# FitzHugh–Nagumo RK4 scan with tanh coupling, then top-two mixture-of-experts feed-forward

A Trainium2 kernel in raw Bass, and a series of changes to it. Each change is traced through the code, then its result is given.

The kernel integrates 128 time steps of four Runge-Kutta stages each, grouped into 16 blocks of 32 stages. In every stage the scalar engine forms `th_hi`, `th` and `square`, the tensor engine multiplies by the coupling matrix into `coup_ps`, and the vector engine builds the next state. Eight clipped states of a block collect in `q_trace`. While block `b` is scanned, the same engines and GpSimd run the feed-forward of block `b - 1` in fixed stage slots: a router, 17 tiles of up matmuls, SiLU, gate weights spread through `route_ps` into `comb_s`, and down matmuls summed in `down_ps`. All order between engines comes from semaphores whose counts grow over the whole run, and the sync queue stores each finished block.

## The inputs

The reference program's inputs, by name, type and shape:

~~~text
x: float32 [16, 128, 256]
cond_2048: float32 [16, 256]
L0_cond_coupling: float32 [256, 256]
L0_cond_bias: float32 [256]
L0_ffn_W_router: float32 [8, 256]
L0_ffn_W_sgate: float32 [1, 256]
L0_ffn_Ws_gate_up: float32 [256, 1408]
L0_ffn_Ws_down: float32 [704, 256]
L0_ffn_We_gate_up: float32 [8, 256, 352]
L0_ffn_We_down: float32 [8, 176, 256]
~~~

## The kernel

This version passes the check below.

~~~python
import math
import numpy as np
from contextlib import ExitStack
import concourse.bass as bass
from concourse import mybir
F32 = mybir.dt.float32
F16 = mybir.dt.float16
BF16 = mybir.dt.bfloat16
U32 = mybir.dt.uint32
ALU = mybir.AluOpType
ACT = mybir.ActivationFunctionType
AX = mybir.AxisListType
P = 128
B, T, N = 16, 128, 256
KC = N // P
CB = KC * B
STEPS = 8
BLOCKS = T // STEPS
TOK = STEPS * B
STAGES = 4 * STEPS
E, I_MOE, I_SH = 8, 176, 704
F = E * I_MOE + I_SH
TILES = -(-F // P)
FP = TILES * P
GROUP = 4
GROUPS = -(-TILES // GROUP)
DT, EPSILON, ALPHA, BETA, CLAMP = 0.01, 0.08, 0.7, 0.8, 20.0
C = [0.5 * DT, 0.5 * DT, DT, DT / 6.0]
SHIFT = ALPHA / BETA
A1 = C[0] * EPSILON
PB = A1 * BETA
PG = A1 * C[0]
W3 = 11184811 / 2.0 ** 25
W1 = 1.0 - 2.0 * W3
P_IN_Q = [1.0 - PB, 2.0 * (1.0 - PB + PB ** 2), (1.0 - 2.0 * PB + 2.0 * PB ** 2 - 2.0 * PB ** 3) / 3.0]
P_NEXT = 1.0 - PB / 3.0 * (6.0 - 6.0 * PB + 4.0 * PB ** 2 - 2.0 * PB ** 3)
Q_NEXT = [PG / 3.0 * x for x in (1.0 - 2.0 * PB + 2.0 * PB ** 2 - 2.0 * PB ** 3, 2.0 - 2.0 * PB + 2.0 * PB ** 2,
                                 2.0 - 2.0 * PB, 1.0)]
R2_Q1 = 1.0 - PG
R3_Q1 = 1.0 + 2.0 * PB * PG
R3_Q2 = -2.0 * PG
R4_Q1 = -W3 - 2.0 * PB ** 2 * PG / 3.0
R4_Q2 = W3 + 2.0 * PB * PG / 3.0
R4_Q3 = 2.0 * W3 - 2.0 * PG / 3.0
assert np.float32(R3_Q1) == 1.0
SQUARE = [math.sqrt(c / 3.0) for c in C]
LINEAR = [C[0] + 1.0, C[1], C[2], C[3] + W1]
P_LOW, P_HIGH = C[0] * (-CLAMP - SHIFT), C[0] * (CLAMP - SHIFT)
UP_AT = [st for st in range(3, 25) if st % 4 != 2]
SILU_AT = [s + 1 for s in UP_AT]
HIDE_AT = [s + 2 for s in UP_AT]
SPREAD_AT = [12, 15, 19, 23, 27]
COPY_AT = [SPREAD_AT[j // GROUP] + 1 + (j % GROUP) // 2 for j in range(TILES)]
WEIGH_AT = list(range(13, 30))
DOWN_AT = [14, 18, 18, 22, 22, 25, 26, 26, 27, 27, 28, 28, 29, 29, 30, 30, 31]
assert len(UP_AT) == len(DOWN_AT) == len(WEIGH_AT) == TILES and len(SPREAD_AT) == GROUPS
assert all(w >= max(s, c) and d > w for w, s, c, d in zip(WEIGH_AT, HIDE_AT, COPY_AT, DOWN_AT))
WARM = [6, 10, 11] + [max(0, 13 - 12 * UP_AT.count(st) - 8 * DOWN_AT.count(st) - 5 * SPREAD_AT.count(st))
                      for st in range(3, STAGES)]
DRIVES = (C[0], C[2], C[3])
ROUTE_OPS = 7
ROUTE_AT = {1: (0, 1), 2: (2,), 4: (3,), 5: (4,), 6: (5,), 7: (6,)}
FINISH_AT = [2, 3]
def program(nc, x, cond, coupling, bias, w_up, w_down, w_route, identity, spread, iota, e_base, out):
    ctx = ExitStack()
    with ctx:
        def sb(name, shape, dt=F32):
            return ctx.enter_context(nc.sbuf_tensor(name, shape, dt))
        def pb(name):
            return ctx.enter_context(nc.psum_tensor(name, [P, 512], F32))
        def sem(name):
            return ctx.enter_context(nc.semaphore(name))
        xs = sb("xs", [P, T, KC, B])
        cf = sb("cf", [P, KC, N])
        bias_s = sb("bias_s", [P, KC])
        wf = sb("wf", [P, KC, 2, F])
        wd = sb("wd", [P, TILES, N])
        wr = sb("wr", [P, KC, E + 1])
        ident = sb("ident", [P, P])
        ident_b = sb("ident_b", [P, P], BF16)
        sel = sb("sel", [96, FP], BF16)
        iota_s = sb("iota_s", [P, E])
        e_s = sb("e_s", [P, E])
        ones = sb("ones", [P, P])
        c16 = sb("c16", [P, 2, KC, N], F16)
        w16 = sb("w16", [P, 2, KC, 2, FP], F16)
        drive = sb("drive", [P, T, 3, KC, B])
        bias_c = sb("bias_c", [P, 3, KC])
        most = sb("most", [P, 2])
        most1 = sb("most1", [1, 2])
        ebits = sb("ebits", [P, 2], U32)
        scale = sb("scale", [P, 2])
        unscale = sb("unscale", [P, 2])
        c_un = sb("c_un", [P, 4])
        q_trace = sb("q_trace", [P, KC, STEPS, B])
        q_raw = sb("q_raw", [P, KC, B])
        q_in = [None] + [sb(f"q{k}", [P, KC, B]) for k in (2, 3, 4)]
        p_first = sb("p_first", [P, KC, B])
        p_now = sb("p_now", [P, KC, B])
        p_sum = sb("p_sum", [P, KC, B])
        th_hi = sb("th_hi", [P, KC, B], F16)
        th_lo = sb("th_lo", [P, KC, B], F16)
        th = sb("th", [P, KC, B])
        square = sb("square", [P, KC, B])
        cubic = sb("cubic", [P, KC, B])
        force = sb("force", [P, KC, B])
        p_factor = sb("p_factor", [P, 4, KC * B])
        p_part = sb("p_part", [P, 4, KC * B])
        rest = [sb(f"rest{k}", [P, KC, B]) for k in (1, 2, 3, 4)]
        base = sb("base", [P, 3, KC * B])
        base3 = sb("base3", [P, KC, B])
        base4 = sb("base4", [P, KC, B])
        base42 = sb("base42", [P, KC, B])
        q_hi = sb("q_hi", [P, KC, TOK], F16)
        q_lo = sb("q_lo", [P, KC, TOK], F16)
        logit = sb("logit", [P, E + 1])
        top = sb("top", [P, 1])
        shifted = sb("shifted", [P, E])
        expo = sb("expo", [P, E])
        best = sb("best", [P, 8])
        which = sb("which", [P, 8], U32)
        which_f = sb("which_f", [P, 2])
        total = sb("total", [P, 1])
        share = sb("share", [P, 1])
        prob = sb("prob", [P, 2])
        first = sb("first", [P, E])
        second = sb("second", [P, E])
        gate_t = sb("gate_t", [P, 1])
        comb = sb("comb", [P, E + 1])
        comb_r = sb("comb_r", [P, E + 1])
        comb3 = sb("comb3", [P, 3, 32], BF16)
        comb_t = sb("comb_t", [96, TOK], BF16)
        comb_s = sb("comb_s", [P, TILES, TOK])
        act_s = sb("act_s", [P, 4, TOK])
        hidden = sb("hidden", [P, TILES, TOK])
        out_s = sb("out_s", [P, KC, TOK])
        coup_ps = pb("coup_ps")
        route_ps = pb("route_ps")
        up_ps = [pb(f"up_ps{i}") for i in range(4)]
        down_ps = pb("down_ps")
        warm_ps = pb("warm_ps")
        comb_tp = route_ps[0:96, 64:128].bitcast(BF16)
        in_core = sem("in_core")
        in_const = sem("in_const")
        in_x = sem("in_x")
        in_w = sem("in_w")
        in_wd = sem("in_wd")
        setup_v = sem("setup_v")
        setup_t = sem("setup_t")
        setup_a = sem("setup_a")
        zeroed = sem("zeroed")
        q_ready = sem("q_ready")
        q_clipped = sem("q_clipped")
        hi_ready = sem("hi_ready")
        tanh_ready = sem("tanh_ready")
        squared = sem("squared")
        lo_ready = sem("lo_ready")
        coupled = sem("coupled")
        cubed = sem("cubed")
        forced = sem("forced")
        rested = sem("rested")
        p_summed = sem("p_summed")
        p_clipped = sem("p_clipped")
        rest1_ready = sem("rest1_ready")
        p_parted = sem("p_parted")
        based = sem("based")
        based_q = sem("based_q")
        parted = sem("parted")
        q_split = sem("q_split")
        logits_ready = sem("logits_ready")
        routed = sem("routed")
        exp_ready = sem("exp_ready")
        gate_ready = sem("gate_ready")
        prob_ready = sem("prob_ready")
        turned = sem("turned")
        turned_copied = sem("turned_copied")
        spread_ready = sem("spread_ready")
        comb_copied = sem("comb_copied")
        up_ready = sem("up_ready")
        silu_ready = sem("silu_ready")
        hidden_ready = sem("hidden_ready")
        weighed = sem("weighed")
        down_ready = sem("down_ready")
        out_ready = sem("out_ready")
        stored = sem("stored")
        SETUP_V = 21
        PARTS = 6
        BASE_Q = 3
        block = ctx.enter_context(nc.Block())
        def q0_of(i):
            return q_trace[:, :, (i - 1) % STEPS, :]
        def blocks(block_of):
            for b in range(BLOCKS):
                block_of(b, b - 1 if b else None)
        @block.sync
        def _(sync):
            sync.dma_start(cf[:], coupling).then_inc(in_core, 16)
            sync.dma_start(q_trace[:, :, STEPS - 1, :], cond).then_inc(in_core, 16)
            sync.dma_start(q_raw[:], cond).then_inc(in_core, 16)
            sync.dma_start(p_first[:], cond).then_inc(in_core, 16)
            sync.dma_start(bias_s[:], bias).then_inc(in_core, 16)
            sync.dma_start(ident[:], identity).then_inc(in_const, 16)
            sync.dma_start(xs[:], x).then_inc(in_x, 16)
            sync.dma_start(wf[:], w_up).then_inc(in_w, 16)
            sync.dma_start(wr[:], w_route).then_inc(in_const, 16)
            sync.dma_start(sel[:], spread).then_inc(in_const, 16)
            sync.dma_start(iota_s[:], iota).then_inc(in_const, 16)
            sync.dma_start(e_s[:], e_base).then_inc(in_const, 16)
            sync.dma_start(wd[:, 0:TILES - 1, :], w_down[0:(TILES - 1) * P, :].rearrange(
                "(j p) n -> p j n", p=P)).then_inc(in_wd, 16)
            sync.dma_start(wd[0:F % P, TILES - 1, :], w_down[(TILES - 1) * P:F, :]).then_inc(in_wd, 16)
            def store(f):
                sync.wait_ge(out_ready, KC * (f + 1))
                sync.dma_start(out[:, :, bass.ts(f, TOK)], out_s[:]).then_inc(stored, 16)
            for f in range(BLOCKS):
                store(f)
            sync.wait_ge(stored, 16 * BLOCKS)
        @block.scalar
        def _(act):
            act.wait_ge(zeroed, 1)
            nc.scalar.activation(gate_t[:], gate_t[:], ACT.Silu)
            act.wait_ge(in_core, 5 * 16)
            for d, c in enumerate(DRIVES):
                nc.scalar.activation(bias_c[:, d, :], bias_s[:], ACT.Copy, bias=-c * SHIFT, scale=c
                                     ).then_inc(setup_a, 1)
            act.wait_ge(setup_a, 3)
            act.wait_ge(in_x, 16)
            for m in range(KC):
                for d, c in enumerate(DRIVES):
                    nc.scalar.activation(drive[:, :, d, m, :], xs[:, :, m, :], ACT.Identity,
                                         bias=bias_c[:, d, m:m + 1], scale=c).then_inc(setup_a, 1)
            def tanh(b, st):
                if st % 4:
                    q = q_in[st % 4]
                else:
                    q = q_raw
                if isinstance(b, int) and b == 0 and st == 0:
                    act.wait_ge(in_core, 5 * 16)
                else:
                    act.wait_ge(q_ready, b * STAGES + st)
                nc.scalar.activation(th_hi[:], q[:], ACT.Tanh).then_inc(hi_ready, 1)
                nc.scalar.activation(th[:], q[:], ACT.Tanh).then_inc(tanh_ready, 1)
                if st % 4 == 0:
                    t = (b * STAGES + st) // 4
                    if t:
                        act.wait_ge(q_clipped, t)
                    q = q0_of(st // 4)
                else:
                    q = q[:]
                nc.scalar.activation(square[:], q, ACT.Square, scale=SQUARE[st % 4]).then_inc(squared, 1)
            def ffn(f, st):
                if st == 0:
                    act.wait_ge(q_clipped, (f + 1) * STEPS)
                    if not (isinstance(f, int) and f == 0):
                        act.wait_ge(up_ready, f * TILES)
                    nc.scalar.copy(q_hi[:], q_trace[:].rearrange("p m t b -> p m (t b)")).then_inc(q_split, 1)
                if st == 2:
                    act.wait_ge(routed, f * ROUTE_OPS + 1)
                    nc.scalar.activation(gate_t[:], logit[:, E:E + 1], ACT.Tanh, scale=0.5).then_inc(gate_ready, 1)
                if st == 5:
                    act.wait_ge(routed, f * ROUTE_OPS + 5)
                    nc.scalar.mul(prob[:], best[:, 0:2], share[:, 0:1]).then_inc(prob_ready, 1)
                if st in (8, 9):
                    act.wait_ge(parted, f * PARTS + (2, 4)[st - 8])
                    if st == 8:
                        nc.scalar.copy(comb3[:, 0, 0:E + 1], comb[:]).then_inc(parted, 1)
                    else:
                        nc.scalar.copy(comb3[:, 1, 0:E + 1], comb_r[:]).then_inc(parted, 1)
                if st == SPREAD_AT[0] - 1:
                    act.wait_ge(turned, f + 1)
                    nc.scalar.copy(comb_t[:], comb_tp).then_inc(turned_copied, 1)
                for j in range(TILES):
                    if SILU_AT[j] == st:
                        act.wait_ge(up_ready, f * TILES + j + 1)
                        if not (isinstance(f, int) and f * TILES + j < 4):
                            act.wait_ge(hidden_ready, f * TILES + j - 3)
                        nc.scalar.activation(act_s[:, j % 4, :], up_ps[j % 4][:, 0:TOK], ACT.Silu,
                                             scale=unscale[:, 1:2]).then_inc(silu_ready, 1)
                    if COPY_AT[j] == st:
                        act.wait_ge(spread_ready, f * GROUPS + j // GROUP + 1)
                        if not (isinstance(f, int) and f == 0):
                            act.wait_ge(weighed, f * TILES + j - TILES + 1)
                        nc.scalar.copy(comb_s[:, j, :], route_ps[:, (j % GROUP) * TOK:(j % GROUP + 1) * TOK]
                                       ).then_inc(comb_copied, 1)
            def one_block(b, f):
                for st in range(STAGES):
                    tanh(b, st)
                    if f is not None:
                        if isinstance(f, int) and st == 0:
                            act.wait_ge(setup_v, SETUP_V)
                        ffn(f, st)
            blocks(one_block)
            for st in range(STAGES):
                ffn(BLOCKS - 1, st)
        @block.tensor
        def _(pe):
            def largest(n, col):
                pe.wait_ge(setup_v, n)
                nc.tensor.matmul(route_ps[0:1, 0:P], most[:, col:col + 1], ident[:], start=True,
                                 stop=True).then_inc(setup_t, 1)
                pe.wait_ge(setup_v, n + 1)
                nc.tensor.matmul(route_ps[:, 0:1], ones[0:1, :], most1[0:1, col:col + 1], start=True,
                                 stop=True).then_inc(setup_t, 1)
            pe.wait_ge(in_const, 5 * 16)
            largest(1, 0)
            largest(10, 1)
            def couple(b, st):
                pe.wait_ge(hi_ready, b * STAGES + st + 1)
                if isinstance(b, int) and b == 0 and st == 0:
                    pe.wait_ge(setup_v, 9)
                for part in range(2):
                    for m in range(KC):
                        for k in range(KC):
                            nc.tensor.matmul(coup_ps[:, m * B:(m + 1) * B], c16[:, part, k, m * P:(m + 1) * P],
                                             th_hi[:, k, :], start=part == m == k == 0, stop=False,
                                             skip_group_check=True)
                pe.wait_ge(lo_ready, b * STAGES + st + 1)
                for m in range(KC):
                    for k in range(KC):
                        last = nc.tensor.matmul(coup_ps[:, m * B:(m + 1) * B], c16[:, 0, k, m * P:(m + 1) * P],
                                                th_lo[:, k, :], start=False, stop=True, skip_group_check=True)
                last.then_inc(coupled, 1)
            def ffn(f, st):
                first_block = isinstance(f, int) and f == 0
                if st == 0:
                    pe.wait_ge(q_clipped, (f + 1) * STEPS)
                    if not first_block:
                        pe.wait_ge(comb_copied, f * TILES)
                    for k in range(KC):
                        last = nc.tensor.matmul(route_ps[:, 0:E + 1], q_trace[:, k, :, :], wr[:, k, :],
                                                start=k == 0, stop=k == KC - 1)
                    last.then_inc(logits_ready, 1)
                if st == SPREAD_AT[0] - 2:
                    pe.wait_ge(parted, (f + 1) * PARTS)
                    nc.tensor.transpose(comb_tp, comb3[:].rearrange("p a b -> p (a b)"), ident_b[:]
                                        ).then_inc(turned, 1)
                for g in range(GROUPS):
                    if SPREAD_AT[g] == st:
                        if g == 0:
                            pe.wait_ge(turned_copied, f + 1)
                        else:
                            pe.wait_ge(comb_copied, f * TILES + g * GROUP)
                        tiles = range(g * GROUP, min(TILES, (g + 1) * GROUP))
                        for j in tiles:
                            last = nc.tensor.matmul(route_ps[:, (j % GROUP) * TOK:(j % GROUP + 1) * TOK],
                                                    sel[:, j * P:(j + 1) * P], comb_t[:], start=True, stop=True)
                        last.then_inc(spread_ready, 1)
                for j in range(TILES):
                    if UP_AT[j] == st:
                        if j == 0:
                            pe.wait_ge(q_split, 2 * (f + 1))
                        if not (isinstance(f, int) and f * TILES + j < 4):
                            pe.wait_ge(hidden_ready, f * TILES + j - 3)
                        for h in range(2):
                            n = 0
                            for k in range(KC):
                                for part, q in ((0, q_hi), (0, q_lo), (1, q_hi)):
                                    last = nc.tensor.matmul(
                                        up_ps[j % 4][:, h * TOK:(h + 1) * TOK],
                                        w16[:, part, k, h, j * P:(j + 1) * P], q[:, k, :],
                                        start=n == 0, stop=n == 3 * KC - 1)
                                    n += 1
                        last.then_inc(up_ready, 1)
                for j in range(TILES):
                    if DOWN_AT[j] == st:
                        pe.wait_ge(weighed, f * TILES + j + 1)
                        if j == 0 and not first_block:
                            pe.wait_ge(out_ready, KC * f)
                        for m in range(KC):
                            last = nc.tensor.matmul(down_ps[:, m * TOK:(m + 1) * TOK],
                                                    wd[:, j, m * P:(m + 1) * P], hidden[:, j, :],
                                                    start=j == m == 0, stop=j == TILES - 1,
                                                    skip_group_check=True)
                        last.then_inc(down_ready, 1)
            def one_block(b, f):
                for st in range(STAGES):
                    couple(b, st)
                    if f is not None:
                        if isinstance(f, int) and st == 0:
                            pe.wait_ge(in_wd, 2 * 16)
                            pe.wait_ge(setup_v, SETUP_V)
                        ffn(f, st)
                        for _ in range(WARM[st]):
                            nc.tensor.matmul(warm_ps[:, 0:P], c16[:, 0, 0, 0:P], c16[:, 0, 0, 0:P],
                                             start=True, stop=True)
            blocks(one_block)
            for st in range(STAGES):
                ffn(BLOCKS - 1, st)
        @block.vector
        def _(dve):
            done = [0]
            def step(ins):
                done[0] += 1
                ins.then_inc(setup_v, 1)
                dve.wait_ge(setup_v, done[0])
            nc.vector.memset(gate_t[:], 0.0).then_inc(zeroed, 1)
            nc.vector.memset(ones[:], 1.0)
            for x, factor in enumerate((*P_IN_Q, P_NEXT)):
                nc.vector.memset(p_factor[:, x, :], factor)
            nc.vector.memset(comb3[:], 0.0)
            nc.vector.memset(w16[:, :, :, :, F:FP], 0.0)
            nc.vector.memset(wd[(F % P):P, TILES - 1, :], 0.0)
            def power(n, col, source, axis):
                step(nc.vector.tensor_reduce(most[:, col:col + 1], source, axis, ALU.max,
                                             apply_absolute_value=True))
                dve.wait_ge(setup_t, n + 1)
                step(nc.vector.reduce_max(most1[0:1, col:col + 1], route_ps[0:1, 0:P], AX.X))
                dve.wait_ge(setup_t, n + 2)
                e = ebits[:, col:col + 1]
                step(nc.vector.tensor_copy(most[:, col:col + 1], route_ps[:, 0:1]))
                step(nc.vector.tensor_scalar(e, most[:, col:col + 1].bitcast(U32), 0x7F800000, None,
                                             ALU.bitwise_and))
                step(nc.vector.tensor_scalar(e, e, float(15 << 23), None, ALU.max))
                step(nc.vector.tensor_scalar(scale[:, col:col + 1].bitcast(U32), e, -1.0, float(268 << 23),
                                             ALU.mult, ALU.add))
                step(nc.vector.tensor_scalar(unscale[:, col:col + 1].bitcast(U32), e, float(-(14 << 23)), None,
                                             ALU.add))
            dve.wait_ge(in_core, 5 * 16)
            power(0, 0, cf[:], AX.XY)
            step(nc.vector.tensor_scalar(c16[:, 0], cf[:], scale[:, 0:1], None, ALU.mult))
            step(nc.vector.scalar_tensor_tensor(c16[:, 1], cf[:], scale[:, 0:1], c16[:, 0], ALU.mult,
                                                ALU.subtract))
            dve.wait_ge(in_w, 16)
            w_flat = wf[:].rearrange("p k h f -> p (k h f)")
            power(2, 1, w_flat, AX.X)
            w_hi = w16[:, 0].rearrange("p k h f -> p (k h) f")[:, :, 0:F]
            w_lo = w16[:, 1].rearrange("p k h f -> p (k h) f")[:, :, 0:F]
            w_in = wf[:].rearrange("p k h f -> p (k h) f")
            step(nc.vector.tensor_scalar(w_hi, w_in, scale[:, 1:2], None, ALU.mult))
            step(nc.vector.scalar_tensor_tensor(w_lo, w_in, scale[:, 1:2], w_hi, ALU.mult, ALU.subtract))
            dve.wait_ge(in_const, 5 * 16)
            step(nc.vector.tensor_copy(ident_b[:], ident[:]))
            for k in (0, 2, 3):
                last = nc.vector.tensor_scalar(c_un[:, k:k + 1], unscale[:, 0:1], C[k], None, ALU.mult)
            step(last)
            step(nc.vector.tensor_scalar(p_now[:], p_first[:], SHIFT, C[0], ALU.subtract, ALU.mult))
            assert done[0] == SETUP_V
            dve.wait_ge(setup_a, 3 + 3 * KC)
            def parts_of_p():
                nc.vector.tensor_tensor(p_part[:], p_factor[:], p_now[:].rearrange("p m b -> p (m b)").unsqueeze(1)
                                        .to_broadcast([P, 4, CB]), ALU.mult).then_inc(p_parted, 1)
            parts_of_p()
            def scan_stage(b, st, slot):
                i, k = st // 4, st % 4
                n = b * STAGES + st
                t = b * STEPS + i
                q = q_in[k][:] if k else q0_of(i)
                if k == 0 and t:
                    dve.wait_ge(q_ready, n)
                    if i == 1 and b:
                        dve.wait_ge(q_split, 2 * b)
                    nc.vector.tensor_scalar(q, q_raw[:], CLAMP, -CLAMP, ALU.min, ALU.max).then_inc(q_clipped, 1)
                if k == 0:
                    if t:
                        dve.wait_ge(p_clipped, t)
                    nc.vector.tensor_tensor(rest[0][:], drive[:, t, 0], p_now[:], ALU.subtract
                                            ).then_inc(rest1_ready, 1)
                slot()
                if k == 3:
                    dve.wait_ge(q_ready, n)
                    dve.wait_ge(p_summed, t * 4 + 3)
                    nc.vector.scalar_tensor_tensor(p_sum[:], q, Q_NEXT[3], p_sum[:], ALU.mult, ALU.add
                                                   ).then_inc(p_summed, 1)
                dve.wait_ge(tanh_ready, n + 1)
                nc.vector.tensor_tensor(th_lo[:], th[:], th_hi[:], ALU.subtract).then_inc(lo_ready, 1)
                if k == 0 and t:
                    dve.wait_ge(q_clipped, t)
                elif k:
                    dve.wait_ge(q_ready, n)
                if k == 0:
                    dve.wait_ge(p_parted, t + 1)
                    nc.vector.tensor_tensor(base[:], drive[:, t].rearrange("p d m b -> p d (m b)"),
                                            p_part[:, 0:3, :], ALU.subtract).then_inc(based, 1)
                elif k == 1:
                    dve.wait_ge(p_summed, t * 4 + 1)
                    nc.vector.scalar_tensor_tensor(p_sum[:], q, Q_NEXT[1], p_sum[:], ALU.mult, ALU.add
                                                   ).then_inc(p_summed, 1)
                elif k == 2:
                    dve.wait_ge(based_q, t * BASE_Q + 1)
                    nc.vector.scalar_tensor_tensor(rest[2][:], q_in[1][:], R3_Q2, base3[:], ALU.mult, ALU.add
                                                   ).then_inc(rested, 1)
                else:
                    dve.wait_ge(based_q, t * BASE_Q + 3)
                    nc.vector.scalar_tensor_tensor(rest[3][:], q_in[2][:], R4_Q3, base42[:], ALU.mult, ALU.add
                                                   ).then_inc(rested, 1)
                dve.wait_ge(squared, n + 1)
                nc.vector.scalar_tensor_tensor(cubic[:], square[:], LINEAR[k], q, ALU.subtract, ALU.mult
                                               ).then_inc(cubed, 1)
                if k == 0:
                    nc.vector.scalar_tensor_tensor(p_sum[:], q, Q_NEXT[0], p_part[:, 3, :].rearrange(
                        "p (m b) -> p m b", m=KC), ALU.mult, ALU.add).then_inc(p_summed, 1)
                elif k == 1:
                    nc.vector.tensor_tensor(base3[:].rearrange("p m b -> p (m b)"), base[:, 1, :],
                                            q0_of(i), ALU.add).then_inc(based_q, 1)
                elif k == 2:
                    dve.wait_ge(p_summed, t * 4 + 2)
                    nc.vector.scalar_tensor_tensor(p_sum[:], q, Q_NEXT[2], p_sum[:], ALU.mult, ALU.add
                                                   ).then_inc(p_summed, 1)
                else:
                    dve.wait_ge(p_summed, t * 4 + 4)
                    nc.vector.tensor_scalar(p_now[:], p_sum[:], P_HIGH, P_LOW, ALU.min, ALU.max
                                            ).then_inc(p_clipped, 1)
                if k:
                    dve.wait_ge(rested, t * 3 + k)
                else:
                    dve.wait_ge(rest1_ready, t + 1)
                dve.wait_ge(cubed, n + 1)
                nc.vector.tensor_tensor(force[:], rest[k][:], cubic[:], ALU.subtract).then_inc(forced, 1)
                if k == 0:
                    dve.wait_ge(based, t + 1)
                    nc.vector.scalar_tensor_tensor(rest[1][:], q, R2_Q1, base[:, 0, :].rearrange(
                        "p (m b) -> p m b", m=KC), ALU.mult, ALU.add).then_inc(rested, 1)
                elif k == 1:
                    nc.vector.scalar_tensor_tensor(base4[:], q0_of(i), R4_Q1, base[:, 2, :].rearrange(
                        "p (m b) -> p m b", m=KC), ALU.mult, ALU.add).then_inc(based_q, 1)
                elif k == 2:
                    dve.wait_ge(based_q, t * BASE_Q + 2)
                    nc.vector.scalar_tensor_tensor(base42[:], q_in[1][:], R4_Q2, base4[:], ALU.mult, ALU.add
                                                   ).then_inc(based_q, 1)
                elif t + 1 < T:
                    dve.wait_ge(p_clipped, t + 1)
                    parts_of_p()
                dve.wait_ge(forced, n + 1)
                dve.wait_ge(coupled, n + 1)
                nc.vector.scalar_tensor_tensor(
                    q_raw[:] if k == 3 else q_in[k + 1][:], coup_ps[:, 0:CB].rearrange("p (m b) -> p m b", m=KC),
                    c_un[:, (0, 0, 2, 3)[k]:(0, 0, 2, 3)[k] + 1], force[:], ALU.mult, ALU.add
                ).then_inc(q_ready, 1)
            def route(f, r):
                if r:
                    dve.wait_ge(routed, f * ROUTE_OPS + r)
                if r == 0:
                    dve.wait_ge(logits_ready, f + 1)
                    op = nc.vector.tensor_copy(logit[:], route_ps[:, 0:E + 1])
                elif r == 1:
                    op = nc.vector.reduce_max(top[:], logit[:, 0:E], AX.X)
                elif r == 2:
                    op = nc.vector.tensor_scalar(shifted[:], logit[:, 0:E], top[:, 0:1], None, ALU.subtract)
                elif r == 3:
                    dve.wait_ge(exp_ready, f + 1)
                    nc.vector.reduce_sum(total[:], expo[:], AX.X)
                    op = nc.vector.max(best[:], expo[:])
                elif r == 4:
                    nc.vector.reciprocal(share[:], total[:])
                    op = nc.vector.max_index(which[:], best[:], expo[:])
                elif r == 5:
                    op = nc.vector.tensor_copy(which_f[:], which[:, 0:2])
                else:
                    dve.wait_ge(prob_ready, f + 1)
                    for rank, one_hot in enumerate((first, second)):
                        op = nc.vector.tensor_scalar(one_hot[:], iota_s[:], which_f[:, rank:rank + 1],
                                                     prob[:, rank:rank + 1], ALU.is_equal, ALU.mult)
                op.then_inc(routed, 1)
            def finish_chunk(f, m):
                dve.wait_ge(down_ready, TILES * (f + 1))
                if not (isinstance(f, int) and f == 0):
                    dve.wait_ge(stored, 16 * f)
                nc.vector.tensor_tensor(
                    out_s[:, m, :].rearrange("p (t b) -> p t b", t=STEPS),
                    down_ps[:, m * TOK:(m + 1) * TOK].rearrange("p (t b) -> p t b", t=STEPS),
                    xs[:, bass.ts(f, STEPS), m, :], ALU.add).then_inc(out_ready, 1)
            def ffn(f, st):
                for r in ROUTE_AT.get(st, ()):
                    route(f, r)
                for j in range(TILES):
                    if HIDE_AT[j] == st:
                        dve.wait_ge(silu_ready, f * TILES + j + 1)
                        if f:
                            dve.wait_ge(down_ready, f * TILES + j - TILES + 1)
                        nc.vector.scalar_tensor_tensor(hidden[:, j, :], act_s[:, j % 4, :], unscale[:, 1:2],
                                                       up_ps[j % 4][:, TOK:2 * TOK], ALU.mult, ALU.mult
                                                       ).then_inc(hidden_ready, 1)
                if f and st in FINISH_AT:
                    finish_chunk(f - 1, FINISH_AT.index(st))
            def one_block(b, f):
                for st in range(STAGES):
                    def slot(st=st):
                        if f is not None:
                            ffn(f, st)
                    scan_stage(b, st, slot)
            blocks(one_block)
            dve.wait_ge(q_ready, BLOCKS * STAGES)
            nc.vector.tensor_scalar(q_trace[:, :, STEPS - 1, :], q_raw[:], CLAMP, -CLAMP, ALU.min, ALU.max
                                    ).then_inc(q_clipped, 1)
            for st in range(STAGES):
                ffn(BLOCKS - 1, st)
            for m in range(KC):
                finish_chunk(BLOCKS - 1, m)
        @block.gpsimd
        def _(pool):
            pool.wait_ge(setup_v, SETUP_V)
            def ffn(f, st):
                if st == 0:
                    pool.wait_ge(q_split, 2 * f + 1)
                    nc.gpsimd.tensor_tensor(q_lo[:], q_trace[:].rearrange("p m t b -> p m (t b)"), q_hi[:],
                                            ALU.subtract).then_inc(q_split, 1)
                if st == 1:
                    pool.wait_ge(routed, f * ROUTE_OPS + 3)
                    nc.gpsimd.tensor_tensor(expo[:], e_s[:], shifted[:], ALU.pow).then_inc(exp_ready, 1)
                if st == 7:
                    pool.wait_ge(routed, (f + 1) * ROUTE_OPS)
                    pool.wait_ge(gate_ready, f + 1)
                    nc.gpsimd.tensor_tensor(comb[:, 0:E], first[:], second[:], ALU.add).then_inc(parted, 1)
                    nc.gpsimd.tensor_scalar(comb[:, E:E + 1], gate_t[:], 0.5, 0.5, ALU.mult, ALU.add
                                            ).then_inc(parted, 1)
                if st == 8:
                    pool.wait_ge(parted, f * PARTS + 3)
                    nc.gpsimd.tensor_tensor(comb_r[:], comb[:], comb3[:, 0, 0:E + 1], ALU.subtract
                                            ).then_inc(parted, 1)
                if st == 9:
                    pool.wait_ge(parted, f * PARTS + 5)
                    nc.gpsimd.tensor_tensor(comb3[:, 2, 0:E + 1], comb_r[:], comb3[:, 1, 0:E + 1],
                                            ALU.subtract).then_inc(parted, 1)
                for j in range(TILES):
                    if WEIGH_AT[j] == st:
                        pool.wait_ge(hidden_ready, f * TILES + j + 1)
                        pool.wait_ge(comb_copied, f * TILES + j + 1)
                        nc.gpsimd.tensor_tensor(hidden[:, j, :], hidden[:, j, :], comb_s[:, j, :], ALU.mult
                                                ).then_inc(weighed, 1)
            def one_block(b, f):
                for st in range(STAGES):
                    if f is not None:
                        ffn(f, st)
            blocks(one_block)
            for st in range(STAGES):
                ffn(BLOCKS - 1, st)
def kernel(x, cond_2048, L0_cond_coupling, L0_cond_bias, L0_ffn_W_router, L0_ffn_W_sgate,
           L0_ffn_Ws_gate_up, L0_ffn_Ws_down, L0_ffn_We_gate_up, L0_ffn_We_down):
    import ml_dtypes
    import numpy as np
    import concourse.bacc as bacc
    from concourse.bass_utils import run_bass_kernel_spmd
    def features_first(w):
        w = np.asarray(w)
        return np.ascontiguousarray(w.reshape(KC, P, *w.shape[1:]).swapaxes(0, 1))
    up = np.asarray(L0_ffn_We_gate_up)
    shared = np.asarray(L0_ffn_Ws_gate_up)
    halves = [np.concatenate([up[:, :, h * I_MOE:(h + 1) * I_MOE].transpose(1, 0, 2).reshape(N, E * I_MOE),
                              shared[:, h * I_SH:(h + 1) * I_SH]], axis=1) for h in range(2)]
    down = np.concatenate([np.asarray(L0_ffn_We_down).reshape(E * I_MOE, N), np.asarray(L0_ffn_Ws_down)])
    spread = np.zeros((96, FP), ml_dtypes.bfloat16)
    for part in range(3):
        for e in range(E):
            spread[32 * part + e, e * I_MOE:(e + 1) * I_MOE] = 1
        spread[32 * part + E, E * I_MOE:F] = 1
    arrays = {
        "x": np.ascontiguousarray(np.asarray(x).reshape(B, T, KC, P).transpose(3, 1, 2, 0)),
        "cond": features_first(np.asarray(cond_2048).T),
        "coupling": features_first(np.asarray(L0_cond_coupling).T),
        "bias": features_first(L0_cond_bias),
        "w_up": features_first(np.stack(halves, axis=1)),
        "w_down": down,
        "w_route": features_first(np.concatenate([np.asarray(L0_ffn_W_router), np.asarray(L0_ffn_W_sgate)]).T),
        "identity": np.eye(P, dtype=np.float32),
        "spread": spread,
        "iota": np.tile(np.arange(E, dtype=np.float32), (P, 1)),
        "e_base": np.full((P, E), np.e, np.float32),
    }
    nc = bacc.Bacc("TRN2", target_bir_lowering=False, num_devices=1)
    args = {n: nc.dram_tensor(f"in_{n}", a.shape, mybir.dt.from_np(a.dtype), kind="ExternalInput").ap()
            for n, a in arrays.items()}
    out = nc.dram_tensor("out_0", (P, KC, T * B), F32, kind="ExternalOutput").ap()
    program(nc, **args, out=out)
    r = run_bass_kernel_spmd(nc, [{f"in_{n}": a for n, a in arrays.items()}], core_ids=[0])
    got = r.results[0]["out_0"]
    return np.ascontiguousarray(got.reshape(P, KC, T, B).transpose(3, 2, 1, 0).reshape(B, T, N))
~~~

## The check

Each version is built for the chip and then run in the instruction-level simulator with its race detector on. The run must end, and the outputs must be finite and agree with the reference within bounds. A version can fail by a data race (a PSUM bank conflict among them), a semaphore race, a deadlock, NaN or inf, wrong values, a read of memory that it has not written, or a refusal by the build. The simulator fills memory that was never written with NaN and refuses most reads of bytes that still belong to an earlier tile.

## Change 1, to the kernel above

~~~diff
--- before.py
+++ after.py
@@ -447,8 +447,6 @@
                 q = q_in[k][:] if k else q0_of(i)
                 if k == 0 and t:
                     dve.wait_ge(q_ready, n)
-                    if i == 1 and b:
-                        dve.wait_ge(q_split, 2 * b)
                     nc.vector.tensor_scalar(q, q_raw[:], CLAMP, -CLAMP, ALU.min, ALU.max).then_inc(q_clipped, 1)
                 if k == 0:
                     if t:
~~~

The change removes the vector engine's wait on `q_split` before `scan_stage` clips `q_raw` into the first slot of `q_trace` in every block after the first. Two things are to be checked: whether the scalar engine's `q_hi` copy of the previous block has read that slot before the clip writes it, and whether the GpSimd subtraction into `q_lo` has read it by then too.

With `b = 1` and `i = 1` the clip has `t = 9`, `n = 36`, and writes `q_trace[:, :, 0, :]`. On the scalar engine the `q_hi` copy stands between `tanh(1, 0)` and `tanh(1, 1)`. The clip waits for `q_ready` 36, and that increment comes from a vector operation behind `dve.wait_ge(squared, n + 1)` with value 36, the `square` of stage 3. The Trainium skill's page "PSUM — Partial Sum Buffer" calls the ScalarE queue strict FIFO, so the copy precedes that square and its read is over.

The GpSimd subtraction starts at `q_split` 1 and raises it to 2. The remaining wait for 2 is `pe.wait_ge(q_split, 2 * (f + 1))` at `UP_AT[0]`, stage 3, placed behind `couple(1, 3)`, whose last matmul raises `coupled` to 36. The vector engine first waits on this block's GpSimd work at `exp_ready`, in `slot()` of stage 4, behind the clip. So `q_ready` can reach 36 while GpSimd still reads slot 0, and the clip overwrites `q_trace` under that read.

Verdict: it fails with a data race.

Result: the version failed with a data race.

~~~text
RaceCondition: Single-core race (core 0)
WRITE(q_trace) without proper synchronization with prior op READ(q_trace) which is Pool instruction #6, but this WRITE is only synchronized with Pool instructions through #4.
Prior Instruction I-27851 :  PL TensorTensor wait:S[q_split]>=1 out=[dt.float16@q_lo_set:[[256, 128], [1, 256]]] in=[dt.float32@q_trace_set:[[256, 128], [1, 256]], dt.float16@q_hi_set:[[256, 128], [1, 256]]] op=AluOpType.subtract  update:S[q_split]++1
[cut]
~~~

## Change 2, to the kernel above

~~~diff
--- before.py
+++ after.py
@@ -594,7 +594,7 @@
                     pool.wait_ge(q_split, 2 * f + 1)
                     nc.gpsimd.tensor_tensor(q_lo[:], q_trace[:].rearrange("p m t b -> p m (t b)"), q_hi[:],
                                             ALU.subtract).then_inc(q_split, 1)
-                if st == 1:
+                if st == 2:
                     pool.wait_ge(routed, f * ROUTE_OPS + 3)
                     nc.gpsimd.tensor_tensor(expo[:], e_s[:], shifted[:], ALU.pow).then_inc(exp_ready, 1)
                 if st == 7:
@@ -620,6 +620,7 @@
             def one_block(b, f):
                 for st in range(STAGES):
                     if f is not None:
+                        pool.wait_ge(coupled, b * STAGES + st + 1)
                         ffn(f, st)
             blocks(one_block)
             for st in range(STAGES):
~~~

The change moves GpSimd's `expo` operation from stage 1 to stage 2 and makes GpSimd wait on `coupled` before each stage of `ffn` in `one_block`. Two things are to be checked: whether each awaited `coupled` count is reachable without a GpSimd increment still held behind that wait, and whether `exp_ready` still arrives for the vector engine's `route` step 3 without a circular wait.

`coupled` rises once per `couple(b, st)`, so `b * STAGES + st + 1` is the count after that call. The call needs the tensor and scalar queues past `ffn(f, st - 1)` and, through `th_lo`, the vector queue past its slot `ffn(f, st)`. GpSimd's increments are consumed later: `q_split` from stage 0 at tensor stage 3 and the vector clip of stage 4; `parted` from stages 7, 8, 9 at scalar stages 8, 9 and tensor stage 10; `weighed` from stage `13 + j` at `DOWN_AT[j]`, which the assert `d > w` keeps later. The scalar copies' `weighed` wait concerns the preceding block. No awaited count has a GpSimd increment held behind its own wait.

`expo` now waits for `coupled` `b * 32 + 3` and `routed` `f * ROUTE_OPS + 3`. Route step 2 runs in the vector slot of stage 2, before that stage's `th_lo`. Step 3, which awaits `exp_ready`, stands at stage 4 of `ROUTE_AT`. The vector queue thus feeds both counts first. Stage 1 held only `expo`, so GpSimd's operation order is unchanged, and the closing loop has no `coupled` wait.

Verdict: it passes the check.

Result: the version passed the check.

## Change 3, on top of change 2

~~~diff
--- before.py
+++ after.py
@@ -49,13 +49,13 @@
 UP_AT = [st for st in range(3, 25) if st % 4 != 2]
 SILU_AT = [s + 1 for s in UP_AT]
 HIDE_AT = [s + 2 for s in UP_AT]
-SPREAD_AT = [12, 15, 19, 23, 27]
+SPREAD_AT = [12, 15, 18, 22, 26]
 COPY_AT = [SPREAD_AT[j // GROUP] + 1 + (j % GROUP) // 2 for j in range(TILES)]
 WEIGH_AT = list(range(13, 30))
 DOWN_AT = [14, 18, 18, 22, 22, 25, 26, 26, 27, 27, 28, 28, 29, 29, 30, 30, 31]
 assert len(UP_AT) == len(DOWN_AT) == len(WEIGH_AT) == TILES and len(SPREAD_AT) == GROUPS
 assert all(w >= max(s, c) and d > w for w, s, c, d in zip(WEIGH_AT, HIDE_AT, COPY_AT, DOWN_AT))
-WARM = [6, 10, 11] + [max(0, 13 - 12 * UP_AT.count(st) - 8 * DOWN_AT.count(st) - 5 * SPREAD_AT.count(st))
+WARM = [6, 10, 11] + [max(0, 13 - 12 * UP_AT.count(st) - 8 * DOWN_AT.count(st) - 4 * SPREAD_AT.count(st))
                       for st in range(3, STAGES)]
 DRIVES = (C[0], C[2], C[3])
 ROUTE_OPS = 7
@@ -436,20 +436,25 @@
             step(nc.vector.tensor_scalar(p_now[:], p_first[:], SHIFT, C[0], ALU.subtract, ALU.mult))
             assert done[0] == SETUP_V
             dve.wait_ge(setup_a, 3 + 3 * KC)
-            def parts_of_p():
-                nc.vector.tensor_tensor(p_part[:], p_factor[:], p_now[:].rearrange("p m b -> p (m b)").unsqueeze(1)
-                                        .to_broadcast([P, 4, CB]), ALU.mult).then_inc(p_parted, 1)
-            parts_of_p()
+            def parts_of_p(x):
+                nc.vector.tensor_tensor(p_part[:, x:x + 2], p_factor[:, x:x + 2], p_now[:].rearrange(
+                    "p m b -> p (m b)").unsqueeze(1).to_broadcast([P, 2, CB]), ALU.mult).then_inc(p_parted, 1)
+            parts_of_p(0)
+            parts_of_p(2)
             def scan_stage(b, st, slot):
                 i, k = st // 4, st % 4
                 n = b * STAGES + st
                 t = b * STEPS + i
                 q = q_in[k][:] if k else q0_of(i)
-                if k == 0 and t:
-                    dve.wait_ge(q_ready, n)
-                    if i == 1 and b:
-                        dve.wait_ge(q_split, 2 * b)
-                    nc.vector.tensor_scalar(q, q_raw[:], CLAMP, -CLAMP, ALU.min, ALU.max).then_inc(q_clipped, 1)
+                def update_p():
+                    if k:
+                        dve.wait_ge(p_summed, t * 4 + k)
+                        part = p_sum[:]
+                    else:
+                        dve.wait_ge(p_parted, 2 * (t + 1))
+                        part = p_part[:, 3, :].rearrange("p (m b) -> p m b", m=KC)
+                    nc.vector.scalar_tensor_tensor(p_sum[:], q, Q_NEXT[k], part, ALU.mult, ALU.add
+                                                   ).then_inc(p_summed, 1)
                 if k == 0:
                     if t:
                         dve.wait_ge(p_clipped, t)
@@ -479,23 +484,28 @@
                     dve.wait_ge(based_q, t * BASE_Q + 1)
                     nc.vector.scalar_tensor_tensor(rest[2][:], q_in[1][:], R3_Q2, base3[:], ALU.mult, ALU.add
                                                    ).then_inc(rested, 1)
-                else:
+                    update_p()
+                elif k == 3:
+                    update_p()
                     dve.wait_ge(based_q, t * BASE_Q + 3)
                     nc.vector.scalar_tensor_tensor(rest[3][:], q_in[2][:], R4_Q3, base42[:], ALU.mult, ALU.add
                                                    ).then_inc(rested, 1)
+                dve.wait_ge(tanh_ready, n + 1)
+                nc.vector.tensor_tensor(th_lo[:], th[:], th_hi[:], ALU.subtract).then_inc(lo_ready, 1)
+                if k == 0 and t:
+                    dve.wait_ge(q_clipped, t)
                 dve.wait_ge(squared, n + 1)
                 nc.vector.scalar_tensor_tensor(cubic[:], square[:], LINEAR[k], q, ALU.subtract, ALU.mult
                                                ).then_inc(cubed, 1)
                 if k == 0:
-                    nc.vector.scalar_tensor_tensor(p_sum[:], q, Q_NEXT[0], p_part[:, 3, :].rearrange(
-                        "p (m b) -> p m b", m=KC), ALU.mult, ALU.add).then_inc(p_summed, 1)
+                    update_p()
                 elif k == 1:
-                    nc.vector.tensor_tensor(base3[:].rearrange("p m b -> p (m b)"), base[:, 1, :],
-                                            q0_of(i), ALU.add).then_inc(based_q, 1)
+                    nc.vector.scalar_tensor_tensor(base4[:], q0_of(i), R4_Q1, base[:, 2, :].rearrange(
+                        "p (m b) -> p m b", m=KC), ALU.mult, ALU.add).then_inc(based_q, 1)
                 elif k == 2:
-                    dve.wait_ge(p_summed, t * 4 + 2)
-                    nc.vector.scalar_tensor_tensor(p_sum[:], q, Q_NEXT[2], p_sum[:], ALU.mult, ALU.add
-                                                   ).then_inc(p_summed, 1)
+                    dve.wait_ge(based_q, t * BASE_Q + 2)
+                    nc.vector.scalar_tensor_tensor(base42[:], q_in[1][:], R4_Q2, base4[:], ALU.mult, ALU.add
+                                                   ).then_inc(based_q, 1)
                 else:
                     dve.wait_ge(p_summed, t * 4 + 4)
                     nc.vector.tensor_scalar(p_now[:], p_sum[:], P_HIGH, P_LOW, ALU.min, ALU.max
@@ -510,22 +520,17 @@
                     dve.wait_ge(based, t + 1)
                     nc.vector.scalar_tensor_tensor(rest[1][:], q, R2_Q1, base[:, 0, :].rearrange(
                         "p (m b) -> p m b", m=KC), ALU.mult, ALU.add).then_inc(rested, 1)
-                elif k == 1:
-                    nc.vector.scalar_tensor_tensor(base4[:], q0_of(i), R4_Q1, base[:, 2, :].rearrange(
-                        "p (m b) -> p m b", m=KC), ALU.mult, ALU.add).then_inc(based_q, 1)
-                elif k == 2:
-                    dve.wait_ge(based_q, t * BASE_Q + 2)
-                    nc.vector.scalar_tensor_tensor(base42[:], q_in[1][:], R4_Q2, base4[:], ALU.mult, ALU.add
-                                                   ).then_inc(based_q, 1)
-                elif t + 1 < T:
+                elif k == 3 and t + 1 < T:
                     dve.wait_ge(p_clipped, t + 1)
-                    parts_of_p()
+                    parts_of_p(0)
                 dve.wait_ge(forced, n + 1)
                 dve.wait_ge(coupled, n + 1)
                 nc.vector.scalar_tensor_tensor(
                     q_raw[:] if k == 3 else q_in[k + 1][:], coup_ps[:, 0:CB].rearrange("p (m b) -> p m b", m=KC),
                     c_un[:, (0, 0, 2, 3)[k]:(0, 0, 2, 3)[k] + 1], force[:], ALU.mult, ALU.add
                 ).then_inc(q_ready, 1)
+                if k == 3 and t + 1 < T:
+                    parts_of_p(2)
             def route(f, r):
                 if r:
                     dve.wait_ge(routed, f * ROUTE_OPS + r)
~~~

The change moves three `SPREAD_AT` stages earlier, lowers a `WARM` weight, splits `parts_of_p` in two, and regroups `scan_stage` around a new `update_p`. Two things are to be checked: whether `q_clipped` still receives an increment from a clip of `q_raw` for every count awaited, and whether `base3` is written before `rest[2]` reads it, with `based_q` reaching each awaited count.

`q_clipped` keeps one increment, on the clip after `blocks(one_block)`; the clip at the head of `scan_stage` is deleted. `tanh(0, 4)` and vector stage `n = 4` wait for 1 against 0, so the scan would stop there.

No line writes `base3` now: at `k == 1` `base4` took its place and gives `based_q` 1. At `n = 2` `rest[2]` would read unwritten `base3`, and `base42` would wait for 2 against 1.

Both faults come after a third, at `n = 0`. `parts_of_p(0)` writes `p_part[:, 0:2]` and raises `p_parted` to 1; `parts_of_p(2)` writes `p_part[:, 2:4]` and raises it to 2. `dve.wait_ge(p_parted, t + 1)` still asks for 1, yet `base` reads `p_part[:, 0:3]`, whose index 2 belongs to the second write. The Trainium skill's page "VectorE: DVE Perf Modes" says the DRAIN does not make such a read safe. It measured one intervening operation removing the stale read, and `rest[0]` and `th_lo` intervene, so by that measurement this read alone would not be stale on a chip. The check demands the semaphore order, and the read of `p_part` races.

Verdict: it fails with a data race.

Result: the version failed with a data race.

~~~text
RaceCondition: Single-core race (core 0)
READ(p_part) without proper synchronization with prior op WRITE(p_part) which is DVE instruction #34, but this READ is only synchronized with DVE instructions through #33.
Prior Instruction I-17468 : DVE TensorTensor out=[dt.float32@p_part_set+64:[[128, 128], [1, 64]]] in=[dt.float32@p_factor_set+64:[[128, 128], [1, 64]], dt.float32@p_now_set:[[32, 128], [0, 2], [1, 32]]] op=AluOpType.mult  update:S[p_parted]++1
Current Instruction I-17473 : DVE TensorTensor wait:S[p_parted]>=1 out=[dt.float32@base_set:[[96, 128], [1, 96]]] in=[dt.float32@drive_set:[[12288, 128], [1, 96]], dt.float32@p_part_set:[[128, 128], [1, 96]]] op=AluOpType.subtract  update:S[based]++1
~~~
